# A change to a kernel

A Trainium2 kernel in raw Bass. Each change is traced through the code before it is run; then its result is given, and at the end why.

## The inputs

From the reference program:

~~~python
kernel_name = 'mk_conv_seq_d1_conv_nhwc256_r2_3cfb64'
_drawn_inputs = setup_inputs
def setup_inputs(seed: int=0):
    np.random.seed(seed)
    _w = jnp.asarray
    def _rec_inputs():
        import jax
        import jax.numpy as jnp
        _gk = jax.random.key(seed)
        x = -0.0003929 + 0.9999 * jax.random.normal(jax.random.fold_in(_gk, 1), (16, 32, 32, 128), jnp.float32)
        return x
    x = _rec_inputs()
    def _L0_conv_setup():
        import math
        import jax, jax.numpy as jnp
        import numpy as np
        B, H, W, C = (16, 32, 32, 128)
        _POS = [(-1, -1), (-1, 0), (-1, 1), (0, -1), (0, 0), (0, 1), (1, -1), (1, 0), (1, 1)]
        def _local_attn(hn, w_qkv, b_qkv):
            Bb, Hh, Ww, Cc = hn.shape
            qkv = jnp.einsum('bhwc,dc->bhwd', hn, w_qkv) + b_qkv
            q, k, v = jnp.split(qkv, 3, axis=-1)
            kp = jnp.pad(k, ((0, 0), (1, 1), (1, 1), (0, 0)))
            vp = jnp.pad(v, ((0, 0), (1, 1), (1, 1), (0, 0)))
            scale = 1.0 / math.sqrt(Cc)
            scores = jnp.stack([(q * kp[:, 1 + dy:1 + dy + Hh, 1 + dx:1 + dx + Ww, :]).sum(-1) for dy, dx in _POS], axis=-1) * scale
            w = jax.nn.softmax(scores, axis=-1)
            out = jnp.zeros_like(v)
            for i, (dy, dx) in enumerate(_POS):
                out = out + w[..., i:i + 1] * vp[:, 1 + dy:1 + dy + Hh, 1 + dx:1 + dx + Ww, :]
            return out
        key = jax.random.key(seed)
        ks = jax.random.split(key, 6)
        return {'h': jax.random.normal(ks[0], (B, H, W, C), jnp.float32), 'w_perc': jax.random.normal(ks[1], (3 * C, 1, 3, 3), jnp.float32) * 0.1, 'b_perc': jnp.zeros((3 * C,), jnp.float32), 'w_up1': jax.random.normal(ks[2], (2 * C, 3 * C, 1, 1), jnp.float32) * 0.02, 'b_up1': jnp.zeros((2 * C,), jnp.float32), 'w_up2': jax.random.normal(ks[3], (C, 2 * C, 1, 1), jnp.float32) * 0.02, 'b_up2': jnp.zeros((C,), jnp.float32), 'w_qkv': jax.random.normal(ks[4], (3 * C, C), jnp.float32) * 0.02, 'b_qkv': jnp.zeros((3 * C,), jnp.float32)}
    _L0_conv_all = _L0_conv_setup()
    _L0_conv_in = {k: v for k, v in _L0_conv_all.items() if k in ('w_perc', 'b_perc', 'w_up1', 'b_up1', 'w_up2', 'b_up2', 'w_qkv', 'b_qkv')}
    del _L0_conv_all
    return {'x': x, 'L0_conv_w_perc': _L0_conv_in['w_perc'], 'L0_conv_b_perc': _L0_conv_in['b_perc'], 'L0_conv_w_up1': _L0_conv_in['w_up1'], 'L0_conv_b_up1': _L0_conv_in['b_up1'], 'L0_conv_w_up2': _L0_conv_in['w_up2'], 'L0_conv_b_up2': _L0_conv_in['b_up2'], 'L0_conv_w_qkv': _L0_conv_in['w_qkv'], 'L0_conv_b_qkv': _L0_conv_in['b_qkv']}
def setup_inputs(seed=0):
    import zlib
    import numpy as np
    out = dict(_drawn_inputs(seed))
    spreads = {'L0_conv_b_perc': (0.0, 0.8),
     'L0_conv_b_up1': (0.0, 0.524),
     'L0_conv_b_up2': (0.0, 0.1),
     'L0_conv_b_qkv': (0.0, 0.1)}
    factors = {'L0_conv_w_perc': 3.011, 'L0_conv_w_up1': 2.804}
    for name, (base, spread) in spreads.items():
        noise = np.random.default_rng([zlib.crc32(name.encode()), seed]).standard_normal(out[name].shape)
        drawn = base * np.exp(spread * noise) if base else spread * noise
        out[name] = jnp.asarray(drawn.astype(out[name].dtype))
    for name, factor in factors.items():
        out[name] = (out[name] * factor).astype(out[name].dtype)
    return out
~~~

## The kernel

This version passes the check below. Parts that the changes do not touch are left out, as marked.

~~~python
from contextlib import ExitStack
import numpy as np
import concourse.bass as bass
from concourse import mybir
from concourse.alu_op_type import AluOpType as ALU
ACT = mybir.ActivationFunctionType
AX = mybir.AxisListType
F32 = mybir.dt.float32
F32R = mybir.dt.float32r
BF16 = mybir.dt.bfloat16
P = 128
B, H, W, C = 16, 32, 32, 128
PIX = H * W
TR = P // W
T = H // TR
CH = 512
NCH = PIX // CH
HID = 2 * C
WINDOW = P + 2 * W
VT = C + 1
NEG = -1e30
SCALE = float(C) ** -0.5
K4 = 4
WIN = W // K4
# ... lines 25 to 35 stand in the diff
        for qy in range(TR):
            for qx in range(W):
                for ky in range(-1, TR + 1):
# ... lines 39 to 57 stand in the diff
        def sem(name):
            return ctx.enter_context(nc.semaphore(name))
        def psum(name, banks):
            return ctx.enter_context(nc.psum_tensor(name, [P, banks, CH], F32))
        m_ps = psum("m_ps", 3)
        s_ps = psum("s_ps", 2)
        work = psum("work", 3)
        ident = sb("ident", [P, P])
# ... lines 66 to 70 left out
        b2 = sb("b2", [P, 1])
        bqk = sb("bqk", [P, 2])
# ... lines 73 to 78 stand in the diff
        wqk = sb("wqk", [P, C])
        wqk_hi = sb("wqk_hi", [P, C], F32R)
        wqk_lo = sb("wqk_lo", [P, C], F32R)
        bq_wide = sb("bq_wide", [P, P])
        zeros = sb("zeros", [P, 2, T])
# ... lines 84 to 88 left out
        gt = sb("gt", [P, 4, 3, 3])
# ... lines 90 to 98 stand in the diff
        t = sb("t", [P, NJ, TS])
        thi = sb("thi", [P, 2, NJ, TS], F32R)
        tlo = sb("tlo", [P, 2, NJ, TS], F32R)
        m13 = sb("m13", [P, CH])
# ... lines 103 to 105 left out
        hid = sb("hid", [P, 2, PIX])
# ... lines 107 to 113 left out
        v_sb = sb("v_sb", [P, T, C])
        nz = sb("nz", [P, T])
        negmax = sb("negmax", [P, T])
        z_arg = sb("z_arg", [P, T])
        z_exp = sb("z_exp", [P, T])
        p_sum = sb("p_sum", [P, T])
        rsum = sb("rsum", [P, T])
# ... lines 121 to 144 stand in the diff
        z_base_done = sem("z_base_done")
# ... lines 146 to 152 left out
        bq_wide_done = sem("bq_wide_done")
# ... lines 154 to 160 stand in the diff
        v_ready = sem("v_ready")
# ... lines 162 to 178 stand in the diff
        ru_done = sem("ru_done")
        y_part_done = sem("y_part_done")
        y_done = sem("y_done")
        hid_hi_done = sem("hid_hi_done")
        h_done = sem("h_done")
# ... lines 184 to 194 left out
        o_done = sem("o_done")
        fcge_done = sem("fcge_done")
        tp_done = sem("tp_done")
# ... lines 198 to 207 stand in the diff
            body(2, 0, True, True, True, True)
            body(3, 1, True, True, True, True)
            with eng.Fori(0, (B - 6) // 2) as m:
# ... lines 211 to 217 left out
        def is_last(n):
            return isinstance(n, int) and n == B
        def up_bank(n, c):
            return m_ps[:, c, :] if is_last(n) else work[:, c, :]
# ... lines 222 to 229 left out
        def from_image(n, base):
            return not isinstance(n, int) or n >= base
        block = ctx.enter_context(nc.Block())
        @block.sync
# ... lines 234 to 259 stand in the diff
            for g in range(2):
# ... lines 261 to 277 stand in the diff
                pe.wait_ge(bq_wide_done, 1)
# ... lines 279 to 298 stand in the diff
                b, col = M_PLACE[j]
# ... lines 300 to 302 left out
                if col == 0 and (half == 1 or from_image(n, 1)):
                    pe.wait_ge((m13_done, ru_done, y_done)[b], n * 2 + half)
# ... lines 305 to 310 left out
                for s, (dy, a, c) in enumerate(steps):
                    last = pe.matmul(m_ps[:, b, col:col + S], a[:, j, dy, half * P:(half + 1) * P],
                                     c[:, par, T_PLACE[j], dy * WIN:dy * WIN + S], start=(s == 0),
                                     stop=(s == len(steps) - 1))
                if col:
                    last.then_inc(m_ready, 1)
            def up(n, c):
                if is_last(n):
# ... lines 319 to 324 stand in the diff
                        last = pe.matmul(up_bank(n, c), a[:, half * C:(half + 1) * C],
                                         b[:, half, c * CH:(c + 1) * CH], start=(i == 0), stop=(i == 5))
                        i += 1
                last.then_inc(up_ready, 1)
            def project_q(c, b):
                cols = slice(c * CH, (c + 1) * CH)
                pe.matmul(work[:, b, :], wqk_hi[:, :], h_hi[:, cols], start=True, stop=False)
                pe.matmul(work[:, b, :], wqk_hi[:, :], h_lo[:, cols], start=False, stop=False)
                pe.matmul(work[:, b, :], wqk_lo[:, :], h_hi[:, cols], start=False, stop=True).then_inc(q_ready, 1)
            def project_v(n, part):
                for u, i in enumerate(V_PARTS[part]):
                    last = pe.matmul(v_bank(n, part)[:, u * VT:(u + 1) * VT], h[:, i * P:(i + 1) * P], wvT[:, :],
# ... lines 337 to 346 stand in the diff
                pe.matmul(s[:, 0:2 * WINDOW], ident_bf[:, :],
                          mask_bf[:, kinds:kinds + 2, :].rearrange("p a b -> p (a b)"), start=True, stop=False,
                          skip_group_check=True)
                for u in range(2):
                    i = 2 * j + u
                    last = pe.matmul(s[:, u * WINDOW:(u + 1) * WINDOW], q_sb[:, i * P:(i + 1) * P],
                                     h_around[:, i * P:i * P + WINDOW], start=False, stop=(u == 1),
                                     skip_group_check=True)
                last.then_inc(s_ready, 1)
            def transpose_p(n, g):
# ... lines 357 to 361 left out
                for u in range(4):
                    last = pe.transpose(work[:, 1 + g, u * P:(u + 1) * P], p_sb[:, 4 * g + u, W:W + P], ident[:, :])
                last.then_inc(pt_ready, 1)
            def values(n, g):
# ... lines 366 to 371 left out
                for i, first, end in blocks:
                    above = i * TR - 1
                    last = pe.matmul(work[:, g, (first - g * half) * W:(end - g * half) * W], v_sb[:, i, :],
# ... lines 375 to 387 stand in the diff
                pe.wait_ge(h_lo_done, n * 2 - 1)
                project_q(0, 2)
# ... lines 390 to 396 stand in the diff
                pe.wait_ge(q_done, n * 2)
                scores(n, 2)
                scores(n, 3)
# ... lines 400 to 444 stand in the diff
                    return
                if attn:
                    pe.wait_ge(h_done, n * 2)
# ... lines 448 to 453 left out
                if attn:
                    pe.wait_ge(q_done, n * 2 - 1)
# ... lines 456 to 465 stand in the diff
                if attn:
                    scores(n, 2)
                units(8)
                if attn:
                    scores(n, 3)
# ... lines 471 to 482 stand in the diff
            act.dma_start(wp[:, :, :, :], w_perc.rearrange("(c m) a y x -> c m (a y) x", m=3)).then_inc(filters_in, 16)
            act.dma_start(bp[:, :], b_perc.rearrange("(c m) -> c m", m=3)).then_inc(biases_in, 16)
# ... lines 485 to 509 stand in the diff
                    act.wait_ge(ru_done, n * 2 + half)
                nc.scalar.copy(m13[:, :], m_ps[:, 0, :]).then_inc(m13_done, 1)
            def gelu(n, half):
                act.wait_ge(y_part_done, n * 8 + (4 * half + 4))
                act.wait_ge(y_done, n * 2 + (half + 1))
                if isinstance(n, int) and n == 0:
# ... lines 516 to 522 stand in the diff
                    nc.scalar.activation(weff[i][:, dy, :], w1T[:, 0, :], ACT.Copy,
                                         scale=wg[:, M_ORDER[i], 0, dy:dy + 1]).then_inc(weff0_done, 1)
            def prime_gelu():
# ... lines 526 to 537 stand in the diff
                act.wait_ge(weff_done, 6 * (i + 1) + 3)
                nc.scalar.copy(whi[:, j, :, :], weff[i]).then_inc(whi_done, 1)
# ... lines 540 to 542 left out
                    high_t(0, 0)
# ... lines 544 to 569 stand in the diff
                        act.wait_ge(max_done, n * 4 + (i // 2 - 3))
                    nc.scalar.activation(p_sb[:, i, :], s_bank(n, i // 2)[:, (i % 2) * WINDOW:(i % 2 + 1) * WINDOW],
                                         ACT.Exp, bias=negmax[:, i:i + 1],
                                         accum_out=p_sum[:, i:i + 1]).then_inc(p_done, 1)
                def exp_zero(g):
# ... lines 575 to 582 stand in the diff
                    gelu(n - 1, 1)
                if conv:
                    take_m13(n, 0)
# ... lines 586 to 594 stand in the diff
                    for c in range(NCH):
                        act.wait_ge(q_ready, n * 2 + (c - 1))
                        nc.scalar.activation(q_sb[:, c * CH:(c + 1) * CH], work[:, 2 if c == 0 else 0, :],
# ... lines 598 to 608 left out
                if attn:
                    for i in range(4, T):
                        exp(i)
# ... lines 612 to 624 stand in the diff
            dve.wait_ge(filters_in, 16)
            g0, g1, g2 = (wp[:, :, :, i] for i in range(3))
            done = [0]
            def step(instruction):
# ... lines 629 to 638 left out
            step(nc.vector.tensor_tensor(wg[:, 1, :, :], gt[:, 0, :, :], g1, ALU.add))
            step(nc.vector.tensor_tensor(wg[:, 2, :, :], gt[:, 0, :, :], g1, ALU.subtract))
            dve.wait_ge(filters_done, 8)
            step(nc.vector.tensor_tensor(wg[:, 3, :, :], gt[:, 2, :, :], gt[:, 3, :, :], ALU.add))
# ... lines 643 to 654 stand in the diff
                                               op1=ALU.add).then_inc(ab_done, 1)
                nc.vector.scalar_tensor_tensor(out=rows(ab[:, 1, :]), in0=d1, scalar=-4.0, in1=d3, op0=ALU.mult,
                                               op1=ALU.add).then_inc(ab_done, 1)
            def transform(n, par):
                dve.wait_ge(fcge_done, n * 3 + 3)
                f, c, g, e = fc[:, 0, :], fc[:, 1, :], ge[:, 0, :], ge[:, 1, :]
                for j, a, by, b in ((3, f, 2.0, c), (4, f, -2.0, c), (0, g, 4.0, c), (5, f, -4.0, e)):
                    nc.vector.scalar_tensor_tensor(out=t[:, T_PLACE[j], :], in0=a, scalar=by, in1=b, op0=ALU.mult,
                                                   op1=ALU.add).then_inc(td_done, 1)
# ... lines 664 to 667 left out
            for dy in range(3):
                nc.vector.tensor_scalar(weff[0][:, dy, :], w1T[:, 0, :], wg[:, M_ORDER[0], 0, dy:dy + 1], None,
                                        ALU.mult).then_inc(weff_done, 1)
            for i, j in enumerate(M_ORDER):
                for m in (1, 2):
                    for dy in range(3):
# ... lines 674 to 677 left out
                        nc.vector.scalar_tensor_tensor(out=weff[i][:, dy, :], in0=w1T[:, m, :],
                                                       scalar=wg[:, j, m, dy:dy + 1], in1=weff[i][:, dy, :],
                                                       op0=ALU.mult, op1=ALU.add).then_inc(weff_done, 1)
# ... lines 681 to 690 left out
            nc.vector.tensor_tensor(b1eff[:, :], work[:, 2, 0:2], b1[:, :], ALU.add).then_inc(b1_done, 1)
# ... lines 692 to 697 left out
            nc.vector.tensor_scalar(z_base[:, :], zeros[:, 1, :], bqk_s[:, 0:1], None,
                                    ALU.add).then_inc(z_base_done, 1)
            dve.wait_ge(z_base_done, 1)
            def combine(n, half):
# ... lines 702 to 706 left out
                nc.vector.tensor_tensor(ps_sb[:, :], m13[:, :], m_ps[:, 1, :], ALU.add).then_inc(ps_done, 1)
                nc.vector.tensor_tensor(ru_sb[:, :], m13[:, :], m_ps[:, 1, :], ALU.subtract).then_inc(ru_done, 1)
            def combine_y(n, half):
                i = half + 1
                if from_image(n, 1):
                    dve.wait_ge(hid_done, n * 2 + (half - 1))
# ... lines 713 to 730 stand in the diff
            def take_v(n, part):
# ... lines 732 to 735 left out
                nc.vector.tensor_tensor(v_sb[:, first:end, :], sums[:, :, 0:C],
                                        bv[:, :].unsqueeze(1).to_broadcast([P, len(tiles), C]),
                                        ALU.add).then_inc(v_done, 1)
                nc.vector.tensor_tensor(nz[:, first:end], sums[:, :, C], z_base[:, first:end],
                                        ALU.add).then_inc(v_done, 1)
# ... lines 741 to 754 left out
            def sums(n, g):
                tiles = slice(4 * g, 4 * g + 4)
                dve.wait_ge(z_exp_done, n * 2 + (g - 1))
                nc.vector.tensor_tensor(z_exp[:, tiles], z_exp[:, tiles], zeros[:, 0, tiles],
                                        ALU.mult).then_inc(sums_done, 1)
                dve.wait_ge(p_done, n * 8 + (4 * g - 4))
                dve.wait_ge(sums_done, n * 4 + (2 * g - 3))
                nc.vector.tensor_tensor(p_sum[:, tiles], p_sum[:, tiles], z_exp[:, tiles],
                                        ALU.add).then_inc(sums_done, 1)
                dve.wait_ge(sums_done, n * 4 + (2 * g - 2))
                nc.vector.reciprocal(rsum[:, tiles], p_sum[:, tiles]).then_inc(rsum_done, 1)
            def edges(n, g):
# ... lines 767 to 772 left out
                nc.vector.transpose(pt[P - W:P, a - 1:end - 1, P + W:WINDOW],
                                    p_sb[0:W, a:end, 0:W]).then_inc(edges_done, 1)
                e = min(end, T - 1)
                nc.vector.transpose(pt[0:W, first + 1:e + 1, 0:W],
                                    p_sb[P - W:P, first:e, P + W:WINDOW]).then_inc(edges_done, 1)
# ... lines 778 to 783 stand in the diff
                for c in range(NCH):
                    cols = slice(c * CH, (c + 1) * CH)
                    nc.vector.tensor_tensor(hid_lo[:, 1, cols], hid[:, 1, cols], hid_hi[:, 1, cols].bitcast(F32),
                                            ALU.subtract).then_inc(hid_lo_last_done, 1)
            def normalise_last(n):
                tiles = slice(T // 2, T)
                dve.wait_ge(rsum_done, n * 2)
# ... lines 791 to 808 stand in the diff
                    nc.vector.tensor_copy(h_hi[:, cols], h[:, cols]).then_inc(h_hi_done, 1)
                for c in range(NCH):
                    cols = slice(c * CH, (c + 1) * CH)
                    dve.wait_ge(h_hi_done, n * 2 + (c - 1))
                    nc.vector.tensor_tensor(h_lo[:, cols], h[:, cols], h_hi[:, cols].bitcast(F32),
                                            ALU.subtract).then_inc(h_lo_done, 1)
            def body(n, par, conv, attn, store, more):
# ... lines 816 to 821 left out
                if is_last(n):
                    low_hid_last(n - 1)
                if store:
# ... lines 825 to 831 stand in the diff
                    add_h(n, 1)
                if from_image(n, 2):
# ... lines 834 to 840 stand in the diff
                if attn:
# ... lines 842 to 868 left out
                if attn:
                    edges(n, 1)
# ... lines 871 to 877 stand in the diff
            def differences(n, par):
                def plane(k, shift=0):
# ... lines 880 to 886 stand in the diff
                                        xp[:, par, 2:4, :, 1:WIN + 1], xp[:, par, 0:2, :, 1:WIN + 1],
                                        ALU.subtract).then_inc(fcge_done, 1)
                nc.gpsimd.tensor_tensor(rows(ge[:, 0, :]), plane(3, -1), plane(1), ALU.subtract).then_inc(fcge_done, 1)
                nc.gpsimd.tensor_tensor(rows(ge[:, 1, :]), plane(0, 1), plane(2), ALU.subtract).then_inc(fcge_done, 1)
                pool.wait_ge(ab_done, n * 2 + 2)
                nc.gpsimd.tensor_tensor(t[:, T_PLACE[1], :], ab[:, 0, :], ab[:, 1, :], ALU.add).then_inc(tp_done, 1)
# ... lines 893 to 899 left out
            def low_hid(n, half, c):
                cols = slice(c * CH, (c + 1) * CH)
                pool.wait_ge(hid_hi_done, n * 2 + (half + 1))
                nc.gpsimd.tensor_tensor(hid_lo[:, half, cols], hid[:, half, cols],
                                        hid_hi[:, half, cols].bitcast(F32), ALU.subtract).then_inc(hid_lo_done, 1)
            def normalise(n, g):
                tiles = slice(4 * g, 4 * g + 4)
                pool.wait_ge(rsum_done, n * 2 + (g - 1))
                nc.gpsimd.tensor_tensor(p_sb[:, tiles, :], p_sb[:, tiles, :],
                                        rsum[:, tiles].unsqueeze(2).to_broadcast([P, 4, WINDOW]),
                                        ALU.mult).then_inc(pn_done, 1)
# ... lines 911 to 938 left out
_INS = ["x", "L0_conv_w_perc", "L0_conv_b_perc", "L0_conv_w_up1", "L0_conv_b_up1", "L0_conv_w_up2",
        "L0_conv_b_up2", "L0_conv_w_qkv", "L0_conv_b_qkv"]
def kernel(**inputs):
    import concourse.bacc as bacc
# ... lines 943 to 956 stand in the diff
~~~

## The check

Each version is built for the chip and then run in the instruction-level simulator with its race detector on. The run must end, and the outputs must be finite and agree with the reference within bounds. A version can fail by a data race, a semaphore race, a deadlock, NaN or inf, wrong values, a read of memory that it has not written, or a refusal by the build. The simulator fills memory that was never written with NaN and refuses most reads of bytes that still belong to an earlier tile.

## Change 1, to the kernel above

~~~diff
--- before.py
+++ after.py
@@ -25,11 +25,14 @@
 S = H * WIN
 NJ = 6
 TS = (H + 2) * WIN
-PLANES = (0, 3, 1, 2)
+ROWW = WIN + 2
+PLANE = (H + 2) * ROWW
 M_PLACE = {1: (0, 0), 3: (0, S), 2: (1, 0), 4: (1, S), 0: (2, 0), 5: (2, S)}
 M_ORDER = (1, 3, 2, 4, 0, 5)
 T_PLACE = {j: i for i, j in enumerate(M_ORDER)}
 T_PARTS = (slice(0, 4), slice(4, 6))
+def place(col):
+    return col % K4 * WIN + col // K4
 def window_masks(dtype):
     m = np.full((P, 4, WINDOW), NEG, dtype)
     for kind in range(4):
@@ -39,19 +42,20 @@
                     if abs(ky - qy) > 1 or (kind == 0 and ky < 0) or (kind == 3 and ky >= TR):
                         continue
                     for kx in range(max(0, qx - 1), min(W, qx + 2)):
-                        m[qy * W + qx, kind, (ky + 1) * W + kx] = 0.0
+                        m[qy * W + place(qx), kind, (ky + 1) * W + place(kx)] = 0.0
     return m
 def zero_keys():
     z = np.zeros((P, 2, T), np.float32)
     for i in range(T):
         for q in range(P):
-            qy, qx = i * TR + q // W, q % W
+            qy, qx = i * TR + q // W, q % WIN * K4 + q % W // WIN
             rows = 3 - (qy == 0) - (qy == H - 1)
             cols = 3 - (qx == 0) - (qx == W - 1)
             z[q, 0, i] = 9 - rows * cols
             z[q, 1, i] = 0.0 if rows * cols < 9 else -NEG
     return z
-def build(nc, x, w_perc, b_perc, w_up1, b_up1, w_up2, b_up2, w_qkv, b_qkv, ident_c, ident_bf_c, mask_c, zero_c, out):
+def build(nc, x_planes, x_rows, w_perc, b_perc, w1_c, b_up1, w2_c, b_up2, wqk_c, wv_c, b_qkv, ident_c, ident_bf_c,
+          mask_c, zero_c, out):
     with ExitStack() as ctx:
         def sb(name, shape, dt=F32):
             return ctx.enter_context(nc.sbuf_tensor(name, shape, dt))
@@ -73,6 +77,8 @@
         bv = sb("bv", [P, C])
         w1T = sb("w1T", [P, 3, HID])
         w2T = sb("w2T", [P, 2 * C])
+        wqk_in = sb("wqk_in", [P, 2, C])
+        wv_in = sb("wv_in", [P, C])
         w2hi = sb("w2hi", [P, 2 * C], F32R)
         w2lo = sb("w2lo", [P, 2 * C], F32R)
         wvT = sb("wvT", [P, VT])
@@ -90,9 +96,8 @@
         primer = sb("primer", [P, 1])
         whi = sb("whi", [P, NJ, 3, HID], F32R)
         wlo = sb("wlo", [P, NJ, 3, HID], F32R)
-        x_in = sb("x_in", [P, 2, 2, K4, C])
-        xp = sb("xp", [P, 2, K4, H + 2, WIN + 2])
-        xr = sb("xr", [P, K4, S])
+        xp = sb("xp", [P, 2, K4, H + 2, ROWW])
+        xr = sb("xr", [P, 2, PIX])
         fc = sb("fc", [P, 2, TS])
         ge = sb("ge", [P, 2, TS])
         ab = sb("ab", [P, 2, TS])
@@ -121,24 +126,19 @@
         p_sb = sb("p_sb", [P, T, WINDOW])
         pt = sb("pt", [P, T, WINDOW])
         o_sb = sb("o_sb", [P, PIX])
-        out_sb = sb("out_sb", [P, T, C])
-        w1 = y[:, :, :, :].rearrange("p h k s -> p h (k s)")[:, :, 0:3 * C]
-        wqkv = h[:, 0:3 * C].rearrange("p (j c) -> p j c", j=3)
-        w2 = h[:, 3 * C:3 * C + HID]
-        p_flat, v_flat, out_flat = (a[:, :, :].rearrange("p t c -> p (t c)") for a in (p_sb, v_sb, out_sb))
+        p_flat, v_flat = (a[:, :, :].rearrange("p t c -> p (t c)") for a in (p_sb, v_sb))
         weff = [a.rearrange("p (d o) -> p d o", d=3) for a in
-                (p_flat[:, 0:3 * HID], p_flat[:, 3 * HID:6 * HID], o_sb[:, 0:3 * HID], out_flat[:, 0:3 * HID],
+                (p_flat[:, 0:3 * HID], p_flat[:, 3 * HID:6 * HID], o_sb[:, 0:3 * HID], h[:, 0:3 * HID],
                  v_flat[:, 0:3 * HID], q_sb[:, 0:3 * HID])]
         first_in = sem("first_in")
         filters_in = sem("filters_in")
         biases_in = sem("biases_in")
         weights_in = sem("weights_in")
         x_loaded = [sem(f"x_loaded{i}") for i in range(2)]
+        xr_loaded = [sem(f"xr_loaded{i}") for i in range(2)]
         stored = [sem(f"stored{i}") for i in range(2)]
         zeroed = sem("zeroed")
-        w1t_ready = sem("w1t_ready")
         wt_ready = sem("wt_ready")
-        w1t_copied = sem("w1t_copied")
         wt_copied = sem("wt_copied")
         b1_ready = sem("b1_ready")
         b1_done = sem("b1_done")
@@ -154,7 +154,6 @@
         consts_done = sem("consts_done")
         small_hi_done = sem("small_hi_done")
         small_lo_done = sem("small_lo_done")
-        xt_ready = sem("xt_ready")
         m_ready = sem("m_ready")
         up_ready = sem("up_ready")
         q_ready = sem("q_ready")
@@ -162,17 +161,13 @@
         s_ready = sem("s_ready")
         pt_ready = sem("pt_ready")
         o_ready = sem("o_ready")
-        ot_ready = sem("ot_ready")
-        x_done = sem("x_done")
         thi_done = sem("thi_done")
-        xr_done = sem("xr_done")
         m13_done = sem("m13_done")
         hid_done = sem("hid_done")
         q_done = sem("q_done")
         z_exp_done = sem("z_exp_done")
         p_done = sem("p_done")
         pt_done = sem("pt_done")
-        out_done = sem("out_done")
         ab_done = sem("ab_done")
         td_done = sem("td_done")
         ps_done = sem("ps_done")
@@ -198,10 +193,8 @@
         tlo_done = sem("tlo_done")
         pn_done = sem("pn_done")
         hid_lo_done = sem("hid_lo_done")
-        x_dram = x.rearrange("b (g r) (w k) c -> b (r w) g k c", g=2, k=K4)
-        out_dram = out.rearrange("b (t r) w c -> b (r w) t c", r=TR)
         V_PARTS = (range(0, 3), range(3, 6), range(6, 8))
-        N_W = 7
+        N_W = 8
         def steady(eng, body, last=None):
             body(0, 0, True, False, False, True)
             body(1, 1, True, True, False, True)
@@ -234,26 +227,38 @@
         def _(sp):
             def load(dst, src, **kw):
                 sp.dma_start(dst, src, **kw).then_inc(weights_in, 16)
+            def load_planes(n, par):
+                sp.dma_start(xp[:, par, :, :, :].rearrange("p k r w -> p (k r w)"), x_planes[n]).then_inc(
+                    x_loaded[par], 16)
+            def load_rows(n, par):
+                sp.dma_start(xr[:, par, :], x_rows[n]).then_inc(xr_loaded[par], 16)
+            sp.dma_start(w1T[:, :, :].rearrange("p m d -> p (m d)"), w1_c).then_inc(first_in, 16)
+            load_planes(0, 0)
             sp.dma_start(ident[:, :], ident_c).then_inc(first_in, 16)
-            sp.dma_start(w1, w_up1.rearrange("(h p) k a b -> p h (k a b)", p=P)).then_inc(first_in, 16)
-            sp.dma_start(x_in[:, 0, :, :, :], x_dram[0]).then_inc(x_loaded[0], 16)
-            load(w2, w_up2.rearrange("c k a b -> c (k a b)"))
-            load(wqkv, w_qkv.rearrange("(j p) c -> p j c", p=P))
+            load(w2T[:, :], w2_c)
+            load(wqk_in[:, :, :].rearrange("p j c -> p (j c)"), wqk_c)
+            load(wv_in[:, :], wv_c)
             load(bqk[:, :], b_qkv[0:2 * C].rearrange("(j p) -> p j", p=P), allow_slow_non_contiguous=True)
             load(bv[:, :], b_qkv[2 * C:3 * C].partition_broadcast(P))
             load(mask_bf[:, :, :], mask_c)
             load(ident_bf[:, :], ident_bf_c)
             load(zeros[:, :, :], zero_c)
-            sp.dma_start(x_in[:, 1, :, :, :], x_dram[1]).then_inc(x_loaded[1], 16)
+            load_planes(1, 1)
+            load_rows(0, 0)
+            load_rows(1, 1)
             def store_out(n):
                 for g in range(2):
-                    sp.wait_ge(out_done, n * 2 - 3 + g)
-                    sp.dma_start(out_dram[n - 2][:, g * 4:g * 4 + 4, :],
-                                 out_sb[:, g * 4:g * 4 + 4, :]).then_inc(stored[g], 16)
+                    sp.wait_ge(o_done, n * 2 - 3 + g)
+                    sp.dma_start(out[n - 2][:, g * CH:(g + 1) * CH],
+                                 o_sb[:, g * CH:(g + 1) * CH]).then_inc(stored[g], 16)
             def body(n, par, conv, attn, store, more):
                 if conv and (not isinstance(n, int) or n + 2 < B):
-                    sp.wait_ge(xt_ready, n + 1)
-                    sp.dma_start(x_in[:, par, :, :, :], x_dram[n + 2]).then_inc(x_loaded[par], 16)
+                    sp.wait_ge(ab_done, n * 2 + 2)
+                    sp.wait_ge(fcge_done, n * 3 + 3)
+                    load_planes(n + 2, par)
+                if attn and (not isinstance(n, int) or n + 1 < B):
+                    sp.wait_ge(h_done, n * 2)
+                    load_rows(n + 1, 1 - par)
                 if store:
                     store_out(n)
             steady(sp, body, last=store_out)
@@ -261,17 +266,9 @@
                 sp.wait_ge(stored[g], 16 * B)
         @block.tensor
         def _(pe):
-            pe.wait_ge(first_in, 32)
-            for m in range(3):
-                for g in range(2):
-                    last = pe.transpose(m_ps[:, m, g * P:(g + 1) * P], w1[:, g, m:3 * C:3], ident[:, :])
-            last.then_inc(w1t_ready, 1)
             def small_weights():
                 pe.wait_ge(weights_in, 16 * N_W)
-                for g in range(2):
-                    pe.transpose(work[:, 0, g * P:(g + 1) * P], w2[:, g * P:(g + 1) * P], ident[:, :])
-                pe.transpose(work[:, 1, 0:P], wqkv[:, 2, :], ident[:, :])
-                wq, wk = wqkv[:, 0, :], wqkv[:, 1, :]
+                wq, wk = wqk_in[:, 0, :], wqk_in[:, 1, :]
                 pe.matmul(work[:, 1, P:2 * P], wq, wk, start=True, stop=True)
                 pe.matmul(work[:, 1, 2 * P:2 * P + 1], wq, bqk[:, 1:2], start=True, stop=True)
                 pe.matmul(work[:, 1, 2 * P + 1:2 * P + 2], wk, bqk[:, 0:1], start=True, stop=True)
@@ -279,20 +276,12 @@
                 pe.matmul(work[:, 1, 2 * P + 2:2 * P + 3], bq_wide[:, :], bqk[:, 1:2], start=True,
                           stop=True).then_inc(wt_ready, 1)
                 pe.wait_ge(biases_in, 48)
-                pe.wait_ge(w1t_copied, 3)
+                pe.wait_ge(first_in, 32)
                 for g in range(2):
                     for m in range(3):
                         last = pe.matmul(work[:, 2, g:g + 1], w1T[:, m, g * P:(g + 1) * P], bp[:, m:m + 1],
                                          start=(m == 0), stop=(m == 2))
                 last.then_inc(b1_ready, 1)
-            def transpose_x(n, par):
-                pe.wait_ge(x_loaded[par], n * 8 + (8 if par else 16))
-                for k in range(K4):
-                    for g in range(2):
-                        i = 2 * k + g
-                        last = pe.transpose(s_ps[:, i // 4, (i % 4) * P:(i % 4 + 1) * P], x_in[:, par, g, k, :],
-                                            ident[:, :])
-                last.then_inc(xt_ready, 1)
             def unit(n, par, i):
                 half, i = divmod(i, NJ)
                 j = M_ORDER[i]
@@ -319,6 +308,8 @@
                     pe.wait_ge(hid_lo_last_done, c + 1)
                 else:
                     pe.wait_ge(hid_lo_done, n * 4 + (c - 1))
+                    if from_image(n, 2):
+                        pe.wait_ge(o_done, n * 2 + (c - 3))
                 i = 0
                 for half in range(2):
                     for a, b in ((w2hi, hid_hi), (w2hi, hid_lo), (w2lo, hid_hi)):
@@ -337,10 +328,10 @@
                                      start=True, stop=True)
                 last.then_inc(v_ready, 1)
             def scores(n, j):
-                if is_last(n):
+                if is_last(n) and j >= 2:
                     if j == 3:
                         pe.wait_ge(v_done, n * 6 - 2)
-                elif j >= 2:
+                elif j >= 2 or from_image(n, 2):
                     pe.wait_ge(p_done, n * 8 + (2 * j - 10))
                 s = s_bank(n, j)
                 kinds = 0 if j == 0 else 2 if j == T // 2 - 1 else 1
@@ -375,13 +366,8 @@
                                      pt[:, i, (first - above) * W:(end - above) * W], start=(i == blocks[0][0]),
                                      stop=(i == blocks[-1][0]), skip_group_check=True)
                 last.then_inc(o_ready, 1)
-            def transpose_out(n, g):
-                pe.wait_ge(o_done, n * 2 + (g - 3))
-                for u in range(4):
-                    last = pe.transpose(s_ps[:, g, u * P:(u + 1) * P], o_sb[:, (4 * g + u) * P:(4 * g + u + 1) * P],
-                                        ident[:, :])
-                last.then_inc(ot_ready, 1)
             def last_attention(n):
+                pe.wait_ge(o_done, n * 2 - 2)
                 pe.wait_ge(h_done, n * 2)
                 project_v(n, 0)
                 project_v(n, 1)
@@ -390,7 +376,6 @@
                 pe.wait_ge(h_lo_done, n * 2)
                 project_q(1, 0)
                 project_v(n, 2)
-                pe.wait_ge(out_done, n * 2 - 2)
                 pe.wait_ge(q_done, n * 2 - 1)
                 scores(n, 0)
                 scores(n, 1)
@@ -400,45 +385,31 @@
                 transpose_p(n, 0)
                 values(n + 1, 0)
                 transpose_p(n, 1)
-                transpose_out(n + 1, 0)
                 values(n + 1, 1)
-                transpose_out(n + 1, 1)
             def body(n, par, conv, attn, store, more):
                 def units(*which):
                     if conv:
                         for i in which:
                             unit(n, par, i)
                 if isinstance(n, int) and n == 0:
-                    transpose_x(0, 0)
                     small_weights()
                 units(0)
                 if store:
                     transpose_p(n - 1, 1)
                     values(n, 0)
                 units(1)
-                if not attn and conv:
-                    transpose_x(n + 1, 1 - par)
                 if store:
                     values(n, 1)
                 units(2)
-                if store and not is_last(n):
-                    if more:
-                        pe.wait_ge(x_done, n + 2)
-                    transpose_out(n, 0)
                 units(3)
-                if store and not is_last(n):
-                    transpose_out(n, 1)
                 if isinstance(n, int) and n == 1:
                     pe.wait_ge(small_lo_done, 2)
-                    pe.wait_ge(zeroed, 4)
+                    pe.wait_ge(zeroed, 3)
                 if is_last(n):
                     pe.wait_ge(y_done, n * 2)
                 if attn:
                     up(n, 0)
                     up(n, 1)
-                if is_last(n):
-                    transpose_out(n, 0)
-                    transpose_out(n, 1)
                 units(4, 5)
                 if is_last(n):
                     last_attention(n)
@@ -456,10 +427,6 @@
                     project_v(n, 1)
                     pe.wait_ge(q_done, n * 2)
                     project_v(n, 2)
-                    if store:
-                        pe.wait_ge(out_done, n * 2 - 2)
-                    else:
-                        pe.wait_ge(x_done, n + 2)
                     scores(n, 0)
                     scores(n, 1)
                 units(7)
@@ -471,12 +438,6 @@
                 units(9, 10, 11)
                 if attn:
                     transpose_p(n, 0)
-                if not isinstance(n, int) or n + 2 < B:
-                    if attn:
-                        pe.wait_ge(p_done, n * 8)
-                    else:
-                        pe.wait_ge(x_done, n + 2)
-                    transpose_x(n + 2, par)
             steady(pe, body)
         @block.scalar
         def _(act):
@@ -485,25 +446,11 @@
             act.dma_start(b1[:, :], b_up1.rearrange("(h p) -> p h", p=P),
                           allow_slow_non_contiguous=True).then_inc(biases_in, 16)
             act.dma_start(b2[:, :], b_up2.rearrange("(p a) -> p a", a=1)).then_inc(biases_in, 16)
-            def spread_x(n, par):
-                act.wait_ge(xt_ready, n + 1)
-                if from_image(n, 2):
-                    act.wait_ge(xr_done, n * 2 - 2)
-                nc.scalar.copy(xp[:, par, :, 1:H + 1, 1:WIN + 1],
-                               s_ps[:, :, :].rearrange("p a (b r w) -> p (a b) r w", b=2, w=WIN)).then_inc(x_done, 1)
             def high_t(n, par):
                 act.wait_ge(td_done, n * 4 + 4)
                 act.wait_ge(tp_done, n * 2 + 2)
                 for part in T_PARTS:
                     nc.scalar.copy(thi[:, par, part, :], t[:, part, :]).then_inc(thi_done, 1)
-            def copy_x(n, par):
-                if from_image(n, 1):
-                    act.wait_ge(h_done, n * 2)
-                for i, step in enumerate((3, 1)):
-                    k = PLANES[2 * i]
-                    planes = slice(k, k + step + 1, step)
-                    nc.scalar.copy(xr[:, 2 * i:2 * i + 2, :].rearrange("p k (r w) -> p k r w", w=WIN),
-                                   xp[:, par, planes, 1:H + 1, 1:WIN + 1]).then_inc(xr_done, 1)
             def take_m13(n, half):
                 act.wait_ge(m_ready, n * 6 + (3 * half + 1))
                 if half or from_image(n, 1):
@@ -516,7 +463,8 @@
                     act.wait_ge(b1_done, 1)
                 if from_image(n, 1):
                     act.wait_ge(hid_lo_done, n * 4 + (2 * half - 2))
-                nc.scalar.activation(hid[:, half, :], y[:, half, :, :].rearrange("p k s -> p (k s)"), ACT.Gelu,
+                nc.scalar.activation(hid[:, half, :].rearrange("p (r k s) -> p k r s", k=K4, s=WIN),
+                                     y[:, half, :, :].rearrange("p k (r s) -> p k r s", s=WIN), ACT.Gelu,
                                      bias=b1eff[:, half:half + 1]).then_inc(hid_done, 1)
             def first_products(i):
                 for dy in range(3):
@@ -526,12 +474,6 @@
                 nc.scalar.activation(primer[:, :], ident[:, 0:1], ACT.Gelu).then_inc(primed, 1)
             act.wait_ge(first_in, 32)
             prime_gelu()
-            act.wait_ge(w1t_ready, 1)
-            for m in range(3):
-                nc.scalar.copy(w1T[:, m, :], m_ps[:, m, 0:HID]).then_inc(w1t_copied, 1)
-            act.wait_ge(zeroed, 1)
-            spread_x(0, 0)
-            act.wait_ge(w1t_copied, 3)
             act.wait_ge(filters_done, 11)
             first_products(1)
             for i, j in enumerate(M_ORDER):
@@ -544,26 +486,19 @@
                 if i == 3:
                     act.wait_ge(wt_ready, 1)
                     wa = work[:, 1, :]
-                    nc.scalar.copy(wvT[:, 0:C], wa[:, 0:C]).then_inc(wt_copied, 1)
+                    nc.scalar.copy(wvT[:, 0:C], wv_in[:, :]).then_inc(wt_copied, 1)
                     nc.scalar.mul(wqk[:, :], wa[:, C:2 * C], SCALE).then_inc(wt_copied, 1)
                     nc.scalar.mul(wvT[:, C:VT], wa[:, 2 * C:2 * C + 1], SCALE).then_inc(wt_copied, 1)
-                    nc.scalar.copy(w2T[:, :], work[:, 0, 0:2 * C]).then_inc(wt_copied, 1)
                     nc.scalar.mul(bq_s[:, :], wa[:, 2 * C + 1:2 * C + 2], SCALE).then_inc(consts_done, 1)
                     nc.scalar.mul(bqk_s[:, :], wa[:, 2 * C + 2:2 * C + 3], SCALE).then_inc(consts_done, 1)
                 if i == 4:
-                    act.wait_ge(wt_copied, 4)
+                    act.wait_ge(wt_copied, 3)
                     nc.scalar.copy(w2hi[:, :], w2T[:, :]).then_inc(small_hi_done, 1)
                     nc.scalar.copy(wqk_hi[:, :], wqk[:, :]).then_inc(small_hi_done, 1)
             def take_pt(n, g):
                 act.wait_ge(pt_ready, n * 2 + (g - 1))
                 nc.scalar.copy(pt[:, 4 * g:4 * g + 4, W:W + P],
                                work[:, 1 + g, :].rearrange("p (t q) -> p t q", t=4)).then_inc(pt_done, 1)
-            def take_out(n, g):
-                act.wait_ge(ot_ready, n * 2 + (g - 3))
-                if from_image(n, 3):
-                    act.wait_ge(stored[g], n * 16 - 32)
-                nc.scalar.copy(out_sb[:, 4 * g:4 * g + 4, :],
-                               s_ps[:, g, :].rearrange("p (t c) -> p t c", t=4)).then_inc(out_done, 1)
             def body(n, par, conv, attn, store, more):
                 def exp(i):
                     if i % 2 == 0:
@@ -575,8 +510,6 @@
                     tiles = slice(4 * g, 4 * g + 4)
                     act.wait_ge(z_arg_done, n * 4 + (2 * g - 2))
                     nc.scalar.activation(z_exp[:, tiles], z_arg[:, tiles], ACT.Exp).then_inc(z_exp_done, 1)
-                if more:
-                    spread_x(n + 1, 1 - par)
                 if store:
                     take_pt(n - 1, 1)
                 if attn:
@@ -586,9 +519,6 @@
                 t_late = isinstance(n, int) and n == 1
                 if more and not t_late:
                     high_t(n + 1, 1 - par)
-                if store:
-                    take_out(n, 0)
-                    take_out(n, 1)
                 if isinstance(n, int) and n == 1:
                     act.wait_ge(consts_done, 2)
                 if attn:
@@ -612,13 +542,10 @@
                     exp_zero(1)
                 if conv:
                     prime_gelu()
-                    copy_x(n, par)
                 if attn:
                     take_pt(n, 0)
                 if is_last(n):
                     take_pt(n, 1)
-                    take_out(n + 1, 0)
-                    take_out(n + 1, 1)
             steady(act, body)
         @block.vector
         def _(dve):
@@ -643,12 +570,12 @@
             step(nc.vector.tensor_tensor(wg[:, 4, :, :], gt[:, 2, :, :], gt[:, 3, :, :], ALU.subtract))
             step(nc.vector.tensor_scalar(wg[:, 1:3, :, :], wg[:, 1:3, :, :], -1 / 6, None, ALU.mult))
             dve.wait_ge(filters_done, 11)
-            dve.wait_ge(w1t_copied, 3)
+            dve.wait_ge(first_in, 32)
             def rows(a):
                 return a.rearrange("p (r w) -> p r w", w=WIN)
             def transform_ab(n, par):
                 d1, d2, d3, d4 = (xp[:, par, k, :, 1:WIN + 1] for k in range(K4))
-                dve.wait_ge(x_done, n + 1)
+                dve.wait_ge(x_loaded[par], n * 8 + (8 if par else 16))
                 if from_image(n, 1):
                     dve.wait_ge(tlo_done, n * 2)
                 nc.vector.scalar_tensor_tensor(out=rows(ab[:, 0, :]), in0=d2, scalar=-4.0, in1=d4, op0=ALU.mult,
@@ -713,18 +640,19 @@
                 p, s, r, u = ps_sb[:, 0:S], ps_sb[:, S:CH], ru_sb[:, 0:S], ru_sb[:, S:CH]
                 dve.wait_ge(ps_done, n * 2 + i)
                 nc.vector.tensor_tensor(y[:, half, 0, :], p, s, ALU.add).then_inc(y_part_done, 1)
-                nc.vector.scalar_tensor_tensor(out=y[:, half, 3, :], in0=s, scalar=4.0, in1=p, op0=ALU.mult,
+                nc.vector.scalar_tensor_tensor(out=y[:, half, 2, :], in0=s, scalar=4.0, in1=p, op0=ALU.mult,
                                                op1=ALU.add).then_inc(y_part_done, 1)
                 dve.wait_ge(ru_done, n * 2 + i)
-                nc.vector.scalar_tensor_tensor(out=y[:, half, 1, :], in0=u, scalar=8.0, in1=r, op0=ALU.mult,
+                nc.vector.scalar_tensor_tensor(out=y[:, half, 3, :], in0=u, scalar=8.0, in1=r, op0=ALU.mult,
                                                op1=ALU.add).then_inc(y_part_done, 1)
-                nc.vector.scalar_tensor_tensor(out=y[:, half, 2, :], in0=u, scalar=2.0, in1=r, op0=ALU.mult,
+                nc.vector.scalar_tensor_tensor(out=y[:, half, 1, :], in0=u, scalar=2.0, in1=r, op0=ALU.mult,
                                                op1=ALU.add).then_inc(y_part_done, 1)
             def finish_y(n, half):
                 dve.wait_ge(m_ready, n * 6 + (3 * half + 3))
                 dve.wait_ge(y_part_done, n * 8 + (4 * half + 3))
-                y03 = y[:, half, 0:2, :].rearrange("p k s -> p (k s)")
-                nc.vector.tensor_tensor(y03, y03, m_ps[:, 2, :], ALU.add).then_inc(y_done, 1)
+                y03 = y[:, half, 0:4:3, :]
+                nc.vector.tensor_tensor(y03, y03, m_ps[:, 2, :].rearrange("p (k s) -> p k s", k=2),
+                                        ALU.add).then_inc(y_done, 1)
             def high_hid(n, half):
                 dve.wait_ge(hid_done, n * 2 + (half + 1))
                 nc.vector.tensor_copy(hid_hi[:, half, :], hid[:, half, :]).then_inc(hid_hi_done, 1)
@@ -778,6 +706,8 @@
             def add_h(n, g):
                 cols = slice(g * CH, (g + 1) * CH)
                 dve.wait_ge(o_ready, n * 2 + (g - 3))
+                if from_image(n, 3):
+                    dve.wait_ge(stored[g], n * 16 - 32)
                 nc.vector.tensor_tensor(o_sb[:, cols], work[:, g, :], h[:, cols], ALU.add).then_inc(o_done, 1)
             def low_hid_last(n):
                 dve.wait_ge(hid_hi_done, n * 2 + 2)
@@ -791,18 +721,16 @@
                 nc.vector.tensor_tensor(p_sb[:, tiles, :], p_sb[:, tiles, :],
                                         rsum[:, tiles].unsqueeze(2).to_broadcast([P, T // 2, WINDOW]),
                                         ALU.mult).then_inc(pn_last_done, 1)
-            def sum_h(n):
-                by_plane = h.rearrange("p (s k) -> p k s", k=K4)
+            def sum_h(n, par):
                 if is_last(n):
                     dve.wait_ge(o_done, n * 2 - 2)
-                for i, step in enumerate((3, 1)):
-                    k = PLANES[2 * i]
-                    dve.wait_ge(up_ready, n * 2 + (i - 1))
-                    dve.wait_ge(xr_done, n * 2)
-                    nc.vector.scalar_tensor_tensor(
-                        out=by_plane[:, k:k + step + 1:step, :],
-                        in0=up_bank(n, i).rearrange("p (k s) -> p k s", k=2), scalar=b2[:, 0:1],
-                        in1=xr[:, 2 * i:2 * i + 2, :], op0=ALU.add, op1=ALU.add).then_inc(h_done, 1)
+                dve.wait_ge(xr_loaded[1 - par], n * 8 + (8 if par else 0))
+                for c in range(NCH):
+                    cols = slice(c * CH, (c + 1) * CH)
+                    dve.wait_ge(up_ready, n * 2 + (c - 1))
+                    nc.vector.scalar_tensor_tensor(out=h[:, cols], in0=up_bank(n, c), scalar=b2[:, 0:1],
+                                                   in1=xr[:, 1 - par, cols], op0=ALU.add,
+                                                   op1=ALU.add).then_inc(h_done, 1)
                 dve.wait_ge(h_done, n * 2)
                 for c in range(NCH):
                     cols = slice(c * CH, (c + 1) * CH)
@@ -825,7 +753,7 @@
                     add_h(n, 0)
                 if isinstance(n, int) and n == 1:
                     combine(n, 0)
-                    sum_h(n)
+                    sum_h(n, par)
                 if more:
                     transform(n + 1, 1 - par)
                 if store:
@@ -834,7 +762,7 @@
                     if conv:
                         combine(n, 0)
                     if attn:
-                        sum_h(n)
+                        sum_h(n, par)
                 if conv:
                     combine_y(n, 0)
                     finish_y(n, 0)
@@ -871,7 +799,6 @@
             steady(dve, body)
         @block.gpsimd
         def _(pool):
-            nc.gpsimd.memset(xp[:, :, :, :, :], 0.0).then_inc(zeroed, 1)
             nc.gpsimd.memset(h_around[:, 0:W], 0.0).then_inc(zeroed, 1)
             nc.gpsimd.memset(h_around[:, W + PIX:], 0.0).then_inc(zeroed, 1)
             nc.gpsimd.memset(pt[:, :, :], 0.0).then_inc(zeroed, 1)
@@ -880,7 +807,7 @@
                     return xp[:, par, k, :, 1 + shift:WIN + 1 + shift]
                 def rows(a):
                     return a.rearrange("p (r w) -> p r w", w=WIN)
-                pool.wait_ge(x_done, n + 1)
+                pool.wait_ge(x_loaded[par], n * 8 + (8 if par else 16))
                 if from_image(n, 1):
                     pool.wait_ge(td_done, n * 4)
                 nc.gpsimd.tensor_tensor(fc[:, :, :].rearrange("p a (r w) -> p a r w", w=WIN),
@@ -943,14 +870,31 @@
     import ml_dtypes
     from concourse.bass_utils import run_bass_kernel_spmd as run
     nc = bacc.Bacc("TRN2", target_bir_lowering=False, num_devices=1)
-    arrays = {name: np.ascontiguousarray(inputs[name]) for name in _INS}
+    given = {name: np.asarray(inputs[name]) for name in _INS}
+    x = given["x"]
+    planes = np.zeros((B, C, K4, H + 2, ROWW), np.float32)
+    planes[:, :, :, 1:H + 1, 1:WIN + 1] = x.reshape(B, H, WIN, K4, C).transpose(0, 4, 3, 1, 2)
+    arrays = {
+        "x_planes": planes.reshape(B, C, K4 * PLANE),
+        "x_rows": np.ascontiguousarray(x.reshape(B, H, WIN, K4, C).transpose(0, 4, 1, 3, 2)).reshape(B, C, PIX),
+        "w_perc": given["L0_conv_w_perc"],
+        "b_perc": given["L0_conv_b_perc"],
+        "w1": np.ascontiguousarray(given["L0_conv_w_up1"].reshape(HID, C, 3).transpose(1, 2, 0)).reshape(C, 3 * HID),
+        "b_up1": given["L0_conv_b_up1"],
+        "w2": np.ascontiguousarray(given["L0_conv_w_up2"].reshape(C, 2, P).transpose(2, 1, 0)).reshape(P, 2 * C),
+        "b_up2": given["L0_conv_b_up2"],
+        "w_qk": np.ascontiguousarray(given["L0_conv_w_qkv"].reshape(3, C, C)[0:2].transpose(1, 0, 2)).reshape(C, 2 * C),
+        "w_v": np.ascontiguousarray(given["L0_conv_w_qkv"].reshape(3, C, C)[2].T),
+        "b_qkv": given["L0_conv_b_qkv"],
+    }
     arrays["identity"] = np.eye(P, dtype=np.float32)
     arrays["identity_bf16"] = np.eye(P, dtype=ml_dtypes.bfloat16)
     arrays["masks"] = window_masks(ml_dtypes.bfloat16)
     arrays["zero_keys"] = zero_keys()
     args = [nc.dram_tensor(name, a.shape, mybir.dt.from_np(a.dtype), kind="ExternalInput").ap()
             for name, a in arrays.items()]
-    out = nc.dram_tensor("out", (B, H, W, C), F32, kind="ExternalOutput").ap()
+    out = nc.dram_tensor("out", (B, C, PIX), F32, kind="ExternalOutput").ap()
     build(nc, *args, out)
     r = run(nc, [arrays], core_ids=[0])
-    return r.results[0]["out"]
+    rows = r.results[0]["out"].reshape(B, C, H, K4, WIN)
+    return np.ascontiguousarray(rows.transpose(0, 2, 4, 3, 1)).reshape(B, H, W, C)
~~~

### Trace

1. Hunks in order.
- Constants: `PLANES` goes; `ROWW`, `PLANE`, `place` arrive. `window_masks` and `zero_keys` take a permuted column order.
- `build`: new DRAM arguments. SBUF gains `wqk_in`, `wv_in`, a two-slot `xr`; it loses `x_in`, `out_sb`. `weff[3]` moves to `h[:, 0:768]`.
- Semaphores: `xr_loaded` added; `xt_ready`, `x_done`, `xr_done`, `ot_ready`, `out_done`, `w1t_*` removed. `N_W` becomes 8.
- SP: `load_planes`, `load_rows`, store from `o_sb`.
- PE: weight, x and output transposes removed; `up`, `scores`, `last_attention` get new waits; `zeroed` 4 becomes 3.
- ACT: `spread_x`, `copy_x`, `take_out` removed; `gelu` writes a permuted `hid`; `wt_copied` 4 becomes 3.
- DVE: `x_loaded` wait, `y` slots renumbered, `add_h` waits `stored`, `sum_h` rewritten.
- Pool: memset of `xp` removed, `x_loaded` wait. Host: layouts prepared and undone.

2. Pixel order. `x_rows` is (B,C,H,K4,WIN), so column w*4+k sits at r*32 + k*8 + w. `place(col)` is `col % 4 * 8 + col // 4`, the same. In `zero_keys`, `q % WIN * K4 + q % W // WIN` inverts it: position 9 (k=1, w=1) gives 1*4+1 = 5, and `place(5)` = 8+1 = 9. The permutation stays inside a row, so windows shifted by W, and the 32-wide edge transposes, keep their meaning. The final reshape (B,C,H,K4,WIN) with transpose (0,2,4,3,1) restores w, k order. The order agrees throughout.

3. Are the `y` planes renumbered correctly? Old slots 0,1,2,3 held planes 0,3,1,2. The lines now write `4s+p` to 2 (old slot 3, plane 2), `8u+r` to 3 (old slot 1, plane 3) and `2u+r` to 1 (old slot 2, plane 1). `finish_y` adds bank 2 to `y[:, half, 0:4:3, :]`, planes 0 and 3, shape [128,2,256] on both sides. It waits for part 3 of four, which is the plane 3 write. `gelu` maps `k (r s)` to `(r k s)`: four dims including the partition. The SBUF page of the Trainium skill gives operands a 4-D layout, so this is encodable.

4. `h`: `up(n,c)` multiplies hid columns c*512 onward, and `sum_h` adds `xr[:, 1-par, cols]` to bank c for the same columns. All are in r,k,s order. The `hid_lo` pieces are cut by the same columns, so those counts keep their meaning.

5. Weights. `w1[c,m,hid]` = w_up1[hid, 3c+m], as the old strided transpose gave. `w2[p, half*C+c]` = w_up2[c, half*128+p]. `w_qk` is [p,j,c]; `w_v` is [c,d]. All match the old forms. The argument order of `build` equals the order of `arrays`. `load` runs 8 times: `w2T`, `wqk_in`, `wv_in`, `bqk`, `bv`, mask, `ident_bf`, `zeros`; `N_W` = 8. `first_in` gets 32 from `w1T` and `ident`, and ACT, DVE and PE each wait 32 before `w1T`. ACT reads `wv_in` and `w2T` behind `wt_ready`, which PE posts after `weights_in` reached 128.

6. `wt_copied` now has three increments and the printed wait is 3. Pool's memsets are three and PE waits 3. Any further wait on either name in an omitted part cannot be seen.

7. `xp` slots. `x_loaded[par]` waits: image 0 needs 16, image 1 16, image 2 32, image 15 needs 15*8+8 = 128, the eighth odd load. Refill of image n+2 waits `ab_done >= 2n+2` and `fcge_done >= 3n+3`, the last reads of DVE and Pool; `copy_x`, the third reader, is gone. Both engines passed their `x_loaded` waits before those posts, so no two DMAs in flight share a count. The DMA page of the Trainium skill warns of exactly that sharing; it does not occur here. Are the pad cells written without the memset? The host array is zero-filled at 34 by 10 per plane and the DMA covers all 1360 elements.

8. `xr` slots. `sum_h(1)`, par 1, reads slot 0 at 16; `sum_h(2)` slot 1 at 16; `sum_h(3)` slot 0 at 32; `sum_h(16)` slot 1 at 128. `load_rows(n+1, 1-par)` refills the slot just read, after `h_done >= 2n`. Image 15 is loaded at n=14; slot 1 then has eight loads, 128. No count is short.

9. Stores. `add_h(n,g)` brings `o_done` to 2n-3+g, which is SP's wait. At n=2 these are 1 and 2; at n=17, 31 and 32. `add_h(3,g)` waits `stored[g] >= 16`, image 0; `add_h(17,g)` waits 240, image 14. Could SP cycle? Before `store_out(n)` it waits `h_done >= 2n`, and `sum_h(n)` needs `add_h(n)`, which needs the store of n-1, issued in SP's previous body. The chain only goes backwards.

10. PSUM bank reuse after the transposes went. `up(n,c)` overwrites `work[:, c]`, which `add_h(n,c)` reads; the new wait `o_done >= 2n-3+c` is that read. The DVE code issues both `add_h` calls before `sum_h` needs `up_ready`, so PE does not wait on a later DVE step. For the last image `last_attention` begins with `o_done >= 2n-2`.

11. `s_ps`. `scores(2,0)` waits `p_done >= 6`, tiles 4 and 5 of the preceding attention; `scores(2,1)` waits 8. For n=16, j=0 it is 118 = 14*8+6. Each exp follows `max_done`, so the DVE reader is covered too. At n=1, j<2 there is no earlier user, since `transpose_x` is gone. The definition of `s_bank` is left out; the alternation j, j+2 is what the counts imply.

12. Removed order: `spread_x` waited `xt_ready`, which followed all units of the previous image on PE. Does `high_t(n+1)` now overwrite `thi` slot 1-par while PE still reads image n-1? Before it on ACT stands `gelu(n-1, 1)`, waiting `y_done >= 2n`. `finish_y(n-1,1)` had waited `m_ready >= 6(n-1)+6`, the last unit of n-1; `take_m13(n,0)` waits `6n+1` besides. The overwrite is ordered.

13. `weff[3]` in `h`: the old DMA contents are gone from `h`, so the early ACT and DVE writes meet no other owner; 768 of 1024 columns fit. The first later write is `sum_h(1)`, after `up_ready`. PE posts that after image 0's units consumed the high and low filters, whose waits are in left-out lines. The other `weff` aliases, such as `q_sb`, are recycled behind PE in the same way. Pool's memsets touch only the borders of `h_around`.

14. Space shrinks: `x_in` 8 KiB and `out_sb` 4 KiB go, `xr` grows 4 KiB, weights add 1.5 KiB.

15. No fault was found. The riskiest new access is DVE's `o_sb` write under the output DMA, closed by `dve.wait_ge(stored[g], n * 16 - 32)`; next is `thi` without `xt_ready`, closed by the `m_ready` wait inside `finish_y`. The residual risk is an unseen wait on a reduced count, which would hang. The forecast is a pass.

Verdict before the run: it passes the check (chance of passing: 85 in 100).

### Result

The version passed the check. It also gave the right result on a Trainium2 chip.

## Why change 1 passed

A near version failed with a semaphore race:

~~~text
SemaphoreRace: DVE (I-2411) waits for semaphore $103 weights_in >= 112, which can be met by SP (I-55) (incremented it to 16), SP (I-56) (incremented it to 32), SP (I-57) (incremented it to 48), SP (I-58) (incremented it to 64), SP (I-59) (incremented it to 80), SP (I-60) (incremented it to 96), SP (I-61) (incremented it to 112) and also by SP (I-56) (incremented it to 32), SP (I-57) (incremented it to 48), SP (I-58) (incremented it to 64), SP (I-59) (incremented it to 80), SP (I-60) (incremented it to 96), SP (I-61) (incremented it to 112), SP (I-62) (incremented it to 128): on hardware the wait may pass after either.
~~~

From that version to this one:

~~~diff
--- before.py
+++ after.py
@@ -195,5 +195,5 @@
         hid_lo_done = sem("hid_lo_done")
         V_PARTS = (range(0, 3), range(3, 6), range(6, 8))
-        N_W = 7
+        N_W = 8
         def steady(eng, body, last=None):
             body(0, 0, True, False, False, True)
~~~

The near version breaks at the load count behind `weights_in`. The change replaces the loads of `w2` and `wqkv` with three, into `w2T`, `wqk_in` and `wv_in`. With `bqk`, `bv`, `mask_bf`, `ident_bf` and `zeros` that makes eight calls of `load`, all raising one semaphore by 16, to 128. `N_W = 8` makes PE's `pe.wait_ge(weights_in, 16 * N_W)` ask for all 128, so it can pass only when every load has landed.

The near version differs in that constant alone. With `N_W = 7` the threshold is 112. The message shows it met by SP I-55 to I-61 or by I-56 to I-62: the last load or the first may still be missing. The wait it names is DVE I-2411, whose line is left out; PE's printed wait uses the same constant. The kernel before the change had seven loads and `N_W = 7`, so its wait was for the full total.

The rule comes from the message, and the DMA page of the Trainium skill agrees: only the full count means that all data landed, and DMAs in flight together on one semaphore can fill each other's count.

The `x_loaded` and `xr_loaded` slots avoid this: each slot is refilled only after its last reader, and that reader had waited for the previous load.

The trace in hindsight. The forecast was right. Step 5 decided it: it counted eight loads against `N_W` = 8 and the wait of 128, which is the line the near version breaks. It tied the count to PE's wait and did not name the DVE wait, which is left out. Steps 6, 11 and 13 rested partly on left-out lines: further waits on `wt_copied` and `zeroed`, the definition of `s_bank`, and the filter waits of image 0's units. The pass settles, for the simulator, the doubt about an unseen wait on a reduced count; the separate chip run gave the right result.

To carry over. When a change adds or removes DMA loads that share one semaphore, recount the loads and compare 16 times that number with every wait on it. Where the loads are in flight together with nothing to order them, a threshold below the total can pass with any one of them still missing; a load ordered after the wait, or after the loads that the wait counts, is safe.
